# A change to a kernel

A Trainium2 kernel in raw Bass. Each change is traced through the code before it is run; then its result is given, and at the end why.

## The inputs

From the reference program:

~~~python
kernel_name = 'mk_conv_attn_hybrid_d2_conv_nhwc128_r4_824e5c'
~~~

The reference program's inputs, by name, type and shape:

~~~text
x: float32 [16, 16, 16, 32]
L0_conv_w_qkv: float32 [32, 384]
L0_conv_w_out: float32 [128, 32]
L0_conv_b_out: float32 [32]
L0_conv_g_ln: float32 [32]
L0_conv_b_ln: float32 [32]
L1_attn_Wq: float32 [32, 32]
L1_attn_Wk: float32 [32, 32]
L1_attn_Wv: float32 [32, 32]
L1_ffn_W: float32 [32, 32]
L1_ffn_V: float32 [32, 32]
L1_ffn_gamma: float32 [32]
L1_ffn_beta: float32 [32]
~~~

## The kernel

This version passes the check below. Parts that the changes do not touch are left out, as marked.

~~~python
from contextlib import ExitStack
import numpy as np
import concourse.bass as bass
from concourse import mybir
ALU = mybir.AluOpType
ACT = mybir.ActivationFunctionType
F32 = mybir.dt.float32
BF16 = mybir.dt.bfloat16
I32 = mybir.dt.int32
AX_X = mybir.AxisListType.X
P = 128
def conv_attn_rnn(nc, x, w_qkv, w_out, b_out, g_ln, b_ln, w_q, w_k, w_v, w_ffn, v_ffn, gamma, beta, out):
    B, HH, WW, C = x.shape
    T = HH * WW
    G = P // C
    R = B // G
    HALVES = T // P
    HEADS = w_out.shape[0] // C
    TW = HALVES * P
    TB = G * HALVES
    ATTN_SCALE = float(C) ** -0.5
    MASKED = -1e30
    EPS = 1e-5
    assert (P, G, R, HALVES, HEADS) == (128, 4, 4, 2, 4)
    STRIDE = 4
    CHUNKS = T // STRIDE
    WARM = 11
    LEAD = -(-WARM // STRIDE)
    STEPS = WARM + STRIDE
    CHAINS = 2
    RPC = R // CHAINS
    FIRST = 0.5
    AGREE = 2.0 ** -20
    with ExitStack() as ctx:
        def sb(name, shape, dt=F32):
            return ctx.enter_context(nc.sbuf_tensor(name, shape, dt))
        def sem(name):
            return ctx.enter_context(nc.semaphore(name))
        pair = [ctx.enter_context(nc.psum_tensor(f"pair{i}", [P, 2, 512], F32)) for i in range(2)]
        bank = [pair[i // 2][:, i % 2] for i in range(4)]
        bank += [ctx.enter_context(nc.psum_tensor(f"bank{i}", [P, 512], F32)) for i in range(4, 6)]
        opair = ctx.enter_context(nc.psum_tensor("pair3", [P, 2, 512], F32))
        bank += [opair[:, 0], opair[:, 1]]
        x_tok = sb("x_tok", [P, HALVES, R, G, C])
        wqk4 = sb("wqk4", [P, 2 * P])
        wqk4_b = sb("wqk4_b", [P, 2 * P], BF16)
        wout_sb = sb("wout_sb", [P, C])
        wout_sum = sb("wout_sum", [P, 1])
        wout_c = sb("wout_c", [P, C])
        wout_bd = sb("wout_bd", [P, HEADS, C])
        wv_t = sb("wv_t", [P, 2, 2, C])
        proj = sb("proj", [P, HEADS, 4 * C + 2])
        brow = sb("brow", [P, C])
        bsum = sb("bsum", [P, 1])
        gln_bc = sb("gln_bc", [P, C])
        bln_bc = sb("bln_bc", [P, C])
# ... lines 57 to 65 left out
        idle_b = sb("idle_b", [P, 512], BF16)
        ident = sb("ident", [P, P])
        ident_b = sb("ident_b", [P, P], BF16)
        perm = sb("perm", [P, STRIDE, P // STRIDE])
# ... lines 70 to 120 left out
        t2 = sb("t2", [P, R, G * HALVES, C])
        tn2T = sb("tn2T", [P, R, TW])
        wxT = sb("wxT", [P, R, TW])
# ... lines 124 to 127 left out
        wxn = sb("wxn", [P, STRIDE, R, CHUNKS])
        ys = sb("ys", [P, STRIDE, R, CHUNKS])
        warm = sb("warm", [P, WARM, R, CHUNKS + LEAD])
        resid = eqk[:, 0, 0:CHAINS, :].rearrange("p n (m g c) -> p n m g c", m=STRIDE, g=G)
        out_tok = sb("out_tok", [P, CHAINS, G, STRIDE, C])
        diff = eqk[:, 1, 0, 0:R * (CHUNKS - 1)].rearrange("p (r j) -> p r j", r=R)
        worst = sb("worst", [P, 2])
# ... lines 135 to 224 left out
        s_wxn = sem("s_wxn")
        s_pre = [sem(f"s_pre{c}") for c in range(CHAINS)]
        s_y = [sem(f"s_y{c}") for c in range(CHAINS)]
        s_yT = sem("s_yT")
        s_res = [sem(f"s_res{c}") for c in range(CHAINS)]
        s_diff = sem("s_diff")
        s_fin = sem("s_fin")
        s_stored = sem("s_stored")
        s_worst = sem("s_worst")
        s_votes = sem("s_votes")
        s_flag = sem("s_flag")
        s_mm = sem("s_mm")
        s_state = sem("s_state")
        s_kept = sem("s_kept")
        def place(s):
            at = (s - WARM) // STRIDE
            return (s - WARM) % STRIDE, at, max(0, -at)
        def step_by_step(engine):
            engine.wait_ge(s_flag, 1)
            return engine.If(engine.value_load(again[0:1, 0:1], min_val=0, max_val=P) > 0)
        xbank = [bank[4], bank[5], bank[6], bank[5]]
        assert R == 4
        tbank = [bank[4], bank[5], bank[6], bank[6]]
        gbank = [bank[4], bank[4], bank[4], bank[5]]
        vbank = [bank[7], bank[7], bank[7], bank[5]]
        wbank = [bank[6], bank[4], bank[6], bank[4]]
        ybank = [bank[4], bank[7]]
        zbank = [bank[2 * (STEPS % 2)], bank[2 * (STEPS % 2) + 1]]
        vote_bank = bank[2 * ((STEPS + 1) % 2)]
        def part(c, s):
            return bank[2 * (s % 2) + c][:, 0:RPC * CHUNKS].rearrange("p (r j) -> p r j", r=RPC)
        def heads_of(r):
            return z4[:, r].rearrange("p k n -> p (k n)").rearrange("p (i f n) -> p i f n", i=2, f=2)
        def neg_bank(r):
            return bank[7] if r == 0 else bank[5]
        def store(engine, half, time):
            for c in range(CHAINS):
                r = c * RPC + half
                engine.wait_ge(s_fin, time * CHAINS + c + 1)
                engine.dma_start(out.rearrange("b q (j m) c -> (q j) b (m c)", m=STRIDE)[:, G * r:G * (r + 1)],
                                 out_tok[half * CHUNKS:(half + 1) * CHUNKS, c].rearrange("p g m c -> p g (m c)"))\
                    .then_inc(s_stored, 16)
        block = ctx.enter_context(nc.Block())
        @block.sync
        def _(sp):
            def load(r):
                for h in range(HALVES):
                    sp.dma_start(x_tok[:, h, r],
                                 x.rearrange("b (h q) w c -> h (q w) b c", h=HALVES)[h, :, G * r:G * (r + 1)])\
                        .then_inc(s_x[r], 16)
            load(0)
            sp.dma_start(w_raw[:, 0:3 * P], w_qkv).then_inc(s_wraw, 16)
            load(1)
            load(2)
            sp.dma_start(wout_sb[:], w_out).then_inc(s_wout, 16)
            sp.dma_start(brow[:], b_out.partition_broadcast(P)).then_inc(s_wout, 16)
            load(3)
            sp.dma_start(gln_bc[:], g_ln.partition_broadcast(P)).then_inc(s_lnp, 16)
            sp.dma_start(bln_bc[:], b_ln.partition_broadcast(P)).then_inc(s_lnp, 16)
            for n, w in enumerate((w_q, w_k, w_v, w_ffn, v_ffn)):
                sp.dma_start(w_raw[:, 3 * P + n * C:3 * P + (n + 1) * C], w).then_inc(s_wsmall, 16)
            for n, w in enumerate((gamma, beta)):
                at = 3 * P + 5 * C + n
                sp.dma_start(w_raw[:, at:at + 1], w.rearrange("(c a) -> c a", a=1)).then_inc(s_wsmall, 16)
            def residual_out(r):
                if r < 2:
                    sp.wait_ge(s_t2, r + 1)
                else:
                    sp.wait_ge(s_sqin_l, r - 1)
                for h in range(HALVES):
                    at = (r % RPC) * CHUNKS + h * (CHUNKS // 2)
                    sp.dma_start(resid[at:at + CHUNKS // 2, r // RPC].rearrange("j m g c -> j m (g c)"),
                                 t2[:, r, h * G:(h + 1) * G].rearrange("p g c -> p (g c)")).then_inc(s_res[r // RPC], 16)
            residual_out(0)
            residual_out(1)
            residual_out(2)
            residual_out(3)
            store(sp, 0, 0)
            with step_by_step(sp):
                store(sp, 0, 1)
                sp.wait_ge(s_stored, 2 * 16 * R)
            sp.wait_ge(s_stored, 16 * R)
        @block.gpsimd
        def _(pool):
            count = [0]
            def link(ins):
                count[0] += 1
                ins.then_inc(s_pool, 1)
                pool.wait_ge(s_pool, count[0])
            def select(t, op, fill, base, pattern, mult=1):
                return pool.affine_select(out=t, in_=t, compare_op=op, fill=fill, base=base,
                                          pattern=pattern, channel_multiplier=mult)
            link(pool.memset(ident[:], 0.0))
            select(ident[:], ALU.not_equal, 1.0, 0, [[-1, P]]).then_inc(s_ident, 1)
            link(pool.memset(rep_id[:], 0.0))
            select(rep_id[:], ALU.not_equal, 1.0, 0, [[0, G], [-1, C]]).then_inc(s_ident, 1)
            link(pool.memset(halfneg[:], -0.5))
            def block_diagonal():
                link(pool.memset(blockmask[:], 1.0))
                link(select(blockmask[:], ALU.is_ge, 0.0, 0, [[-C, HEADS], [0, C]]))
                select(blockmask[:], ALU.is_ge, 0.0, C - 1, [[C, HEADS], [0, C]], -1).then_inc(s_const, 1)
            def gn_cast(r):
                pool.wait_ge(s_xnT, r + 1)
                pool.tensor_copy(xnT_b[:, r], xnT[:, r]).then_inc(s_xnTb, 1)
            def tnT_cast(r):
                pool.wait_ge(s_tnT, r + 1)
                pool.tensor_copy(tnT_b[:, r], tnT[:, r]).then_inc(s_tnTb, 1)
            def residual_bias(r):
                pool.wait_ge(s_lnp, 32)
                pool.wait_ge(s_x[r], 16 * HALVES)
                pool.tensor_tensor(xb[:, r].rearrange("p (h g) c -> p h g c", h=HALVES), x_tok[:, :, r],
                                   bln_bc[:, None, None, :].broadcast_to([P, HALVES, G, C]), ALU.add).then_inc(s_xb, 1)
            def permutation():
                link(pool.memset(perm[:], 0.0))
                select(perm[:], ALU.not_equal, 1.0, 0, [[-1, STRIDE], [-STRIDE, P // STRIDE]]).then_inc(s_perm, 1)
            def triangles():
                link(pool.memset(mask_ts[:], 0.0))
                link(select(mask_ts[:], ALU.is_ge, MASKED, 0, [[-1, P]]))
                link(pool.memset(mask_st[:], 0.0))
                select(mask_st[:], ALU.is_ge, MASKED, 0, [[1, P]], -1).then_inc(s_tri, 1)
            def values_pad():
                pool.memset(v1[:, :, :, :, C + 1:], 0.0)
                pool.memset(v1[:, :, :, :, C:C + 1], 1.0).then_inc(s_pad, 1)
            def averages():
                link(pool.memset(groupavg[:], 0.0))
                for g in range(G - 1):
                    link(select(groupavg[:], ALU.not_equal, 1.0 / G, -C * g, [[0, G], [-1, C]]))
                select(groupavg[:], ALU.not_equal, 1.0 / G, -C * (G - 1), [[0, G], [-1, C]]).then_inc(s_const, 1)
            def heads(r):
                pool.wait_ge(s_z4, 2 * (r + 1))
                w = heads_of(r)
                link(pool.tensor_tensor(w[:, :, 0], w[:, :, 0], w[:, :, 1], ALU.add))
                w = w[:, :, 0].rearrange("p i (h a n) -> p i h a n", h=HALVES, a=2)
                pool.tensor_tensor(z[:, r].rearrange("p (h i a) c -> p i h a c", h=HALVES, i=2),
                                   w[:, :, :, :, 0:C], w[:, :, :, :, C:2 * C], ALU.add).then_inc(s_z, 1)
            def scale_heads(r):
                pool.wait_ge(s_lnp, 32)
                pool.wait_ge(s_z, r + 1)
                link(pool.tensor_tensor(zg[:, r], z[:, r], gln_bc[:, None, :].broadcast_to([P, 8, C]), ALU.mult))
            def bc(t):
                return t[:, :, None].broadcast_to([P, G * HALVES, C])
            def residual_in(r):
                pool.wait_ge(s_xb, r + 1)
                pool.wait_ge(s_rs[0], r + 1)
                link(pool.tensor_tensor(zg[:, r], zg[:, r], bc(ln_rs[:, 0, r]), ALU.mult))
                pool.tensor_tensor(t1[:, r], zg[:, r], xb[:, r], ALU.add).then_inc(s_t1, 1)
            def add_attention(r):
                pool.wait_ge(s_attn, r + 1)
                pool.tensor_tensor(t2[:, r], attn[:, r], t1[:, r], ALU.add).then_inc(s_t2, 1)
            def center_2(r):
                pool.wait_ge(s_mean, r + 1)
                pool.tensor_tensor(tc[:, 1, r], t2[:, r], bc(ln_mean[:, 2, r]), ALU.subtract).then_inc(s_sqin[2], 1)
            def normalize_2(r):
                pool.wait_ge(s_ve[2], r + 1)
                link(pool.tensor_tensor(ln_rs[:, 2, r], ln_ve[:, 2, r], halfneg[:], ALU.pow))
                pool.tensor_tensor(tn[:, 1, r].rearrange("p h g c -> p (h g) c"), tc[:, 1, r], bc(ln_rs[:, 2, r]),
                                   ALU.mult).then_inc(s_tn[1], 1)
            block_diagonal()
            averages()
# ... lines 384 to 418 left out
            for c in range(CHAINS):
                rr = slice(c * RPC, (c + 1) * RPC)
                pool.wait_ge(s_y[c], STEPS)
                pool.tensor_tensor(diff[:, rr], warm[:, WARM - 1, rr, 1:CHUNKS], ys[:, STRIDE - 1, rr, 0:CHUNKS - 1],
                                   ALU.subtract).then_inc(s_diff, 1)
            with step_by_step(pool):
                with pool.Fori(0, CHUNKS) as j:
                    pool.wait_ge(s_state, (j + 1) * STRIDE + 1)
                    pool.tensor_copy(ys[:, :, :, bass.ds(j, 1)],
                                     state[:].rearrange("p r m -> p m r")[:, :, :, None]).then_inc(s_kept, 1)
        @block.scalar
        def _(act):
            def evac(dst, src, ready, n, done):
                act.wait_ge(ready, n)
                act.copy(dst, src).then_inc(done, 1)
            act.preload_act_table_set("natural_log_exp_and_others")
            def wqk_cast():
                evac(wqk4_b[:], bank[0][:, 0:2 * P], s_rep, 1, s_wqkb)
            def wqk_out():
                evac(wqk4[:], bank[0][:, 0:2 * P], s_rep, 1, s_wqk4)
            def sel_out_qk():
                act.wait_ge(s_rows32, 1)
                n = HALVES * HEADS
                act.copy(sel_q[:].rearrange("p h e c -> p (h e) c"), rows32[:, 0:n, None].broadcast_to([P, n, C]))
                act.copy(sel_k[:], rows32[:, n:n + 1].broadcast_to([P, P])).then_inc(s_sel, 1)
            def sel_out_s():
                act.wait_ge(s_rows32, 1)
                act.copy(sel_s[:], rows32[:, 0:HALVES, None].broadcast_to([P, HALVES, P])).then_inc(s_sel, 1)
            def gn_cast(r):
                act.wait_ge(s_xnT, r + 1)
                act.copy(xnT_b[:, r], xnT[:, r]).then_inc(s_xnTb, 1)
            def gn(r):
                act.wait_ge(s_gnve, r + 1)
                act.activation(gn_log[:, r:r + 1], gn_mv[:, r, 1:2], ACT.Ln, bias=eps_c[:, 0:1]).then_inc(s_gnlog, 1)
                act.wait_ge(s_gnlog, r + 1)
                act.activation(gn_rs[:, r:r + 1], gn_log[:, r:r + 1], ACT.Exp, scale=-0.5).then_inc(s_gnrs, 1)
            def weights_out():
                act.wait_ge(s_wpe, 3)
                act.activation(score_bd[:], bank[7][:, 0:P], ACT.Copy, scale=ATTN_SCALE)
                act.copy(w3_bd[:], bank[7][:, P:4 * P]).then_inc(s_wts, 1)
            def xn1_out(r):
                evac(xn1[:, r, :, :, 0:C], xbank[r][:, 0:256].rearrange("p (h g c) -> p h g c", h=2, g=G),
                     s_xnk, r + 1, s_xn1)
            def exp_a(r, g):
                act.wait_ge(s_qk, r * G + g + 1)
                act.activation(eqk[:, r, g], bank[g][:], ACT.Exp).then_inc(s_expA, 1)
            def square(n, src, r):
                if n == 2 and r >= 2:
                    act.wait_ge(s_sqin_l, r - 1)
                else:
                    act.wait_ge(s_sqin[n], r + 1)
                act.activation(sq[:, n % 2, r], src[:, r], ACT.Square).then_inc(s_sq[n], 1)
            def square_z(r):
                act.wait_ge(s_z, r + 1)
                act.activation(sq[:, 0, r], z[:, r], ACT.Square).then_inc(s_sq[0], 1)
            def gram_out(r):
                evac(gram[:, r].rearrange("p b n -> p (b n)"), gbank[r][:, 0:2 * P], s_gram, r + 1, s_gramS)
            def tnT_out(r):
                evac(tnT[:, r], tbank[r][:, 0:TW], s_T, r + 1, s_tnT)
            def uTb_out(r):
                evac(uT_b[:, r], bank[4][:, 0:TW], s_u, r + 1, s_uTb)
            def uT_out(r):
                evac(uT[:, r], bank[4][:, 0:TW], s_u, r + 1, s_uT)
            def v1_out(r):
                evac(v1[:, r, :, :, 0:C], bank[4][:, 256:512].rearrange("p (h g c) -> p h g c", h=2, g=G),
                     s_u, r + 1, s_v1)
            def values_out(r):
                evac(pvT[:, r], vbank[r][:].rearrange("p (b t) -> p b t", b=2), s_pv, 2 * (r + 1), s_pvT)
            def exp_b(r, g):
                act.wait_ge(s_st, r * G + g + 1)
                if g == 0:
                    act.wait_ge(s_out, 2 * (r + 1))
                act.activation(probsT[:, r, g], bank[g][:, 0:3 * P], ACT.Exp).then_inc(s_expB, 1)
            def tn2T_out(r):
                evac(tn2T[:, r], wbank[r][:, 0:TW], s_T2, r + 1, s_tn2T)
            def ffn_out(r):
                if r == R - 1:
                    act.wait_ge(s_bnst, R)
                evac(wxT[:, r], wbank[r][:, 0:TW], s_wx, r + 1, s_wxS)
            logs = [0]
            def rstd(n, r):
                act.wait_ge(s_ve[n], r + 1)
                act.activation(ln_log[:, n, r], ln_sum[:, n, r], ACT.Ln, bias=eps_c[:, 0:1], scale=1.0 / C).then_inc(s_log, 1)
                logs[0] += 1
                act.wait_ge(s_log, logs[0])
                act.activation(ln_rs[:, n, r], ln_log[:, n, r], ACT.Exp, scale=-0.5).then_inc(
                    s_rs_l if n == 2 else s_rs[n], 1)
            def square_1(r):
                square(1, tc[:, 0], r)
            def square_2(r):
                square(2, tc[:, 1], r)
            def small4_out():
                evac(small4[:], bank[7][:, 0:5 * C + 2], s_rep, 2, s_small4)
# ... lines 512 to 609 left out
            tn2T_out(3)
            ffn_out(2)
            ffn_out(3)
            act.activation(table_in[:], halfneg[:, 0:1], ACT.Sigmoid)
            for s in range(STEPS):
                m, at, j0 = place(s)
                for c in range(CHAINS):
                    rr = slice(c * RPC, (c + 1) * RPC)
                    dst = warm[:, s, rr, j0:CHUNKS] if s < WARM else ys[:, s - WARM, rr, :]
                    if s == 0:
                        if c == 0:
                            act.wait_ge(s_rows, 2)
                        act.wait_ge(s_bnsc, 1)
                        act.wait_ge(s_wxS, R)
                        act.activation(warm[:, 0, rr, j0:j0 + CHUNKS].rearrange("p r (h j) -> p r h j", h=HALVES),
                                       wxT[:, rr].rearrange("p r (h m j) -> p m r h j", h=HALVES, m=STRIDE)[:, m],
                                       ACT.Sigmoid, bias=bn_sc[:, 7:8], scale=bn_sc[:, 4:5]).then_inc(s_y[c], 1)
                        continue
                    else:
                        act.wait_ge(s_pre[c], s)
                        src = part(c, s)[:, :, j0:]
                    act.activation(dst, src, ACT.Sigmoid).then_inc(s_y[c], 1)
            store(act, 1, 0)
            with step_by_step(act):
                with act.Fori(0, CHUNKS) as j:
                    act.wait_ge(s_kept, j + 1)
                    for m in range(STRIDE):
                        act.wait_ge(s_mm, j * STRIDE + (m + 1))
                        act.activation(state[:, :, m], bank[m % 4][:, 0:R], ACT.Sigmoid).then_inc(s_state, 1)
                store(act, 1, 1)
        @block.vector
        def _(dve):
            count = [0]
            def link(ins):
                count[0] += 1
                ins.then_inc(s_dve, 1)
                dve.wait_ge(s_dve, count[0])
            dve.memset(idle_b[:], 1.0).then_inc(s_idle, 1)
            dve.memset(max_b16[:], 0.0)
            dve.memset(smax_b[:], 0.0)
            dve.memset(ones_f[:], 1.0)
            dve.memset(xn1[:, :, :, :, C:], 1.0)
            dve.memset(eps_c[:], EPS)
            dve.memset(wv_t[:], 0.0)
            dve.memset(proj[:], 0.0).then_inc(s_rows, 1)
            dve.wait_ge(s_rows, 1)
            dve.wait_ge(s_ident, 1)
            dve.tensor_copy(ident_b[:], ident[:])
            link(dve.tensor_scalar(negid_b[:], ident[:], -1.0, None, ALU.mult))
            dve.tensor_reduce(rows32[:], ident[:].rearrange("p (g c) -> p c g", g=G), AX_X, ALU.max).then_inc(s_rows32, 1)
            def gn_stats_of(r):
                dve.wait_ge(s_xT, r + 1)
                link(dve.bn_stats(gn_stats[:, r], xbank[r][:, 0:TW]))
                dve.bn_aggr(gn_mv[:, r], gn_stats[:, r]).then_inc(s_gnve, 1)
            def gn_apply(r):
                dve.wait_ge(s_gnrs, r + 1)
                dve.tensor_scalar(xnT[:, r], xbank[r][:, 0:TW], gn_mv[:, r, 0:1], gn_rs[:, r:r + 1],
                                  ALU.subtract, ALU.mult).then_inc(s_xnT, 1)
            def weights_1():
                dve.wait_ge(s_const, 1)
                dve.wait_ge(s_wout, 32)
                link(dve.tensor_reduce(wout_sum[:], wout_sb[:], AX_X, ALU.add))
                link(dve.tensor_scalar(wout_sum[:], wout_sum[:], 1.0 / C, None, ALU.mult))
                link(dve.tensor_scalar(wout_c[:], wout_sb[:], wout_sum[:, 0:1], ATTN_SCALE, ALU.subtract, ALU.mult))
                dve.tensor_tensor(wout_bd[:], wout_c[:, None, :].broadcast_to([P, HEADS, C]), blockmask[:],
                                  ALU.mult).then_inc(s_wprep, 1)
            def bias_rows():
                dve.wait_ge(s_const, 1)
                dve.wait_ge(s_wout, 32)
                for b in range(2):
                    dve.tensor_tensor(ctxo[:, b, :, 2 * C:2 * C + 2],
                                      blockmask[:, 0:2, 0:1].rearrange("p h o -> p o h").broadcast_to([P, G, 2]),
                                      blockmask[:, 2:4, 0:1].rearrange("p h o -> p o h").broadcast_to([P, G, 2]), ALU.add)
                link(dve.tensor_reduce(bsum[:], brow[:], AX_X, ALU.add))
                link(dve.tensor_scalar(bsum[:], bsum[:], 1.0 / C, None, ALU.mult))
                for a in range(2):
                    at = 2 * C * a + C
# ... lines 687 to 690 left out
            def weights_2():
                dve.wait_ge(s_wpe, 1)
                dve.tensor_copy(wv_t[:, :, 0, :], bank[7][:, None, 0:C].broadcast_to([P, 2, C])).then_inc(s_wev, 1)
            def weights_3():
                dve.wait_ge(s_wpe, 2)
# ... lines 696 to 701 left out
            def weights_4():
                dve.wait_ge(s_small4, 1)
                dve.tensor_tensor(small_bd[:], small4[:, 0:5 * C].rearrange("p (n c) -> p n c", n=5)[:, :, None, :]
                                  .broadcast_to([P, 5, G, C]), blockmask[:, None].broadcast_to([P, 5, G, C]),
                                  ALU.mult).then_inc(s_wprep, 1)
            def recurrence_start():
                dve.wait_ge(s_small4, 1)
                link(dve.tensor_reduce(vsum[:, 0:1], small4[:, 4 * C:5 * C], AX_X, ALU.add))
                dve.scalar_tensor_tensor(out=vsum[:, 1:2], in0=vsum[:, 0:1], scalar=FIRST, in1=bet4,
                                         op0=ALU.mult, op1=ALU.add)
                dve.memset(warm[:, :, :, 0:LEAD], 0.0).then_inc(s_rows, 1)
            def max_a(r, i):
                dve.wait_ge(s_maxA, r * G + 2 * i + 2)
                dve.tensor_reduce(max_b16[:, r, 2 * i:2 * i + 2, 0:HALVES * HEADS],
                                  pair[i][:, :, 0:256].rearrange("p g (n d) -> p g n d", d=C), AX_X, ALU.max)
                dve.tensor_reduce(max_b16[:, r, 2 * i:2 * i + 2, HALVES * HEADS], pair[i][:, :, 256:512],
                                  AX_X, ALU.max).then_inc(s_redA, 1)
            def shift_a(r):
                dve.wait_ge(s_negA, r + 1)
                dve.tensor_copy(ashift[:, r], neg_bank(r)[:, 384:]).then_inc(s_shA, 1)
            def contexts(r):
# ... lines 723 to 728 left out
                dve.tensor_tensor(ctxo[:, r % 2, :, 0:2 * C].rearrange("p (b a) n -> p b a n", b=2),
                                  m[:, :, 0:4 * C].rearrange("p b (a n) -> p b a n", a=2),
                                  rk[:, :, :, None].broadcast_to([P, 2, 2, 2 * C]), ALU.mult).then_inc(s_ctxS, 1)
            def heads(r, i):
                dve.wait_ge(s_out, 2 * r + i + 1)
# ... lines 734 to 736 left out
                dve.tensor_tensor(heads_of(r)[:, i].rearrange("p f (k s c) -> p f k s c", k=4, s=2),
                                  o[:, :, :, 0:2 * C].rearrange("p f k (s c) -> p f k s c", s=2),
                                  rq[:, :, :, :, None].broadcast_to([P, 2, 4, 2, C]), ALU.mult).then_inc(s_z4, 1)
            def bc(t):
                return t[:, :, None].broadcast_to([P, G * HALVES, C])
# ... lines 742 to 748 left out
            def mean(n, src, r):
                link(dve.tensor_reduce(ln_mean[:, n, r], src[:, r], AX_X, ALU.add))
                return dve.tensor_scalar(ln_mean[:, n, r], ln_mean[:, n, r], 1.0 / C, None, ALU.mult)
            def center(n, src, r, done):
                link(dve.tensor_reduce(ln_mean[:, n, r], src[:, r], AX_X, ALU.add))
                dve.scalar_tensor_tensor(out=tc[:, n - 1, r], in0=bc(ln_mean[:, n, r]), scalar=-1.0 / C, in1=src[:, r],
                                         op0=ALU.mult, op1=ALU.add).then_inc(done, 1)
            def normalize(n, r):
                if n == 2:
                    dve.wait_ge(s_rs_l, r - 1)
                else:
                    dve.wait_ge(s_rs[n], r + 1)
                dve.tensor_tensor(tn[:, n - 1, r].rearrange("p h g c -> p (h g) c"), tc[:, n - 1, r],
                                  bc(ln_rs[:, n, r]), ALU.mult).then_inc(s_tn_l if n == 2 else s_tn[0], 1)
            def gain(r):
                dve.wait_ge(s_t1, r + 1)
                center(1, t1, r, s_sqin[1])
            def max_b(r, i):
                dve.wait_ge(s_maxB, r * G + 2 * i + 2)
                dve.tensor_reduce(smax_b[:, r, 2 * i:2 * i + 2, 0], pair[i][:, :, 0:P], AX_X, ALU.max)
                dve.tensor_reduce(smax_b[:, r, 2 * i:2 * i + 2, 1], pair[i][:, :, P:3 * P],
                                  AX_X, ALU.max).then_inc(s_redB, 1)
            def shift_b(r):
                dve.wait_ge(s_negB, r + 1)
                dve.tensor_copy(sshift[:, r], bank[5 if r else 7][:, 0:P]).then_inc(s_shB, 1)
            def attend(r):
                dve.wait_ge(s_pvk, r + 1)
                pv = vbank[r][:].rearrange("p (k n) -> p k n", n=2 * C)
                link(dve.reciprocal(psum_r[:, r], pv[:, :, C]))
                dve.tensor_tensor(attn[:, r], pv[:, :, 0:C], bc(psum_r[:, r]), ALU.mult).then_inc(s_attn, 1)
            def add_attention(r):
                dve.wait_ge(s_attn, r + 1)
                link(dve.tensor_tensor(t2[:, r], attn[:, r], t1[:, r], ALU.add))
            def gain_2(r):
                center(2, t2, r, s_sqin_l)
            def mean_2(r):
                dve.wait_ge(s_t2, r + 1)
                mean(2, t2, r).then_inc(s_mean, 1)
            def wx_stats(r):
                dve.wait_ge(s_wx if r == R - 1 else s_wxS, r + 1)
                dve.bn_stats(bn_stats[:, r], wbank[r][:, 0:TW] if r == R - 1 else wxT[:, r]).then_inc(s_bnst, 1)
            gn_stats_of(0)
            weights_2()
# ... lines 792 to 877 left out
            dve.scalar_tensor_tensor(out=bn_mv[:, 1:2], in0=bn_mv[:, 0:1], scalar=bn_mv[:, 0:1], in1=bn_mv[:, 1:2],
                                     op0=ALU.mult, op1=ALU.add).then_inc(s_bnin, 1)
            dve.wait_ge(s_bnp, 1)
            dve.tensor_scalar(bn_sc[:, 2:3], bank[5][:, 0:1], -1.0, None, ALU.mult)
            link(dve.tensor_scalar(bn_sc[:, 3:4], bank[5][:, 1:2], EPS, None, ALU.add))
            dve.scalar_tensor_tensor(out=bn_sc[:, 0:1], in0=bank[5][:, 0:1], scalar=bn_sc[:, 2:3],
                                     in1=bn_sc[:, 3:4], op0=ALU.mult, op1=ALU.add).then_inc(s_bnve, 1)
            dve.wait_ge(s_bnrs, 1)
            link(dve.tensor_tensor(bn_sc[:, 4:5], bn_sc[:, 1:2], gam4, ALU.mult))
            dve.scalar_tensor_tensor(out=bn_sc[:, 7:8], in0=bn_sc[:, 4:5], scalar=bn_sc[:, 2:3], in1=vsum[:, 1:2],
                                     op0=ALU.mult, op1=ALU.add).then_inc(s_bnsc, 1)
            dve.scalar_tensor_tensor(out=bn_sc[:, 6:7], in0=bn_sc[:, 4:5], scalar=bn_sc[:, 2:3], in1=bet4,
                                     op0=ALU.mult, op1=ALU.add).then_inc(s_bnsc, 1)
            dve.wait_ge(s_bnsc, 2)
            dve.wait_ge(s_wxS, R)
            def input_of(m):
                dve.tensor_scalar(wxn[:, m].rearrange("p r (h j) -> p r h j", h=HALVES),
                                  wxT[:].rearrange("p r (h m j) -> p m r h j", h=HALVES, m=STRIDE)[:, m],
                                  bn_sc[:, 4:5], bn_sc[:, 6:7], ALU.mult, ALU.add).then_inc(s_wxn, 1)
            def seed_1():
                m, at, j0 = place(1)
                half = CHUNKS // HALVES
                for h in range(HALVES):
                    lo, hi = max(h * half, j0 + at), min((h + 1) * half, CHUNKS + at)
                    ins = dve.tensor_scalar(
                        pair[1][:, :, 0:RPC * CHUNKS].rearrange("p c (r j) -> p c r j", r=RPC)[:, :, :, lo - at:hi - at],
                        wxT[:].rearrange("p (c r) (h m j) -> p m c r h j", c=CHAINS, h=HALVES, m=STRIDE)
                        [:, m, :, :, h, lo - h * half:hi - h * half],
                        bn_sc[:, 4:5], bn_sc[:, 6:7], ALU.mult, ALU.add)
                ins.then_inc(s_seed, 1)
            def seed(s):
                m, at, j0 = place(s)
                if s <= STRIDE + 1:
                    dve.wait_ge(s_wxn, min(s - 1, STRIDE))
                if s >= 3:
                    for c in range(CHAINS):
                        dve.wait_ge(s_y[c], s - 1)
                dve.tensor_copy(pair[s % 2][:, :, 0:RPC * CHUNKS].rearrange("p c (r j) -> p c r j", r=RPC)[:, :, :, j0:],
                                wxn[:, m].rearrange("p (c r) j -> p c r j", c=CHAINS)[:, :, :, j0 + at:CHUNKS + at])\
                    .then_inc(s_seed, 1)
            dve.wait_ge(s_full, 1)
            seed_1()
            for s in range(2, STRIDE + 2):
                input_of(place(s)[0])
                seed(s)
            dve.memset(state[:, :, STRIDE - 1:], 0.0).then_inc(s_state, 1)
            for s in range(STRIDE + 2, STEPS):
                seed(s)
            def residual(time, c, ms, at):
                dve.wait_ge(s_yT, 2 * CHAINS * time + at)
                dve.wait_ge(s_res[c], 16 * RPC * HALVES)
                yt = ybank[c] if ms.start == 0 else zbank[c]
                return dve.tensor_tensor(out_tok[:, c, :, ms].rearrange("p g m c -> p m g c"),
                                         yt[:, ms.start * P:ms.stop * P].rearrange("p (m g c) -> p m g c", g=G, c=C),
                                         resid[:, c, ms], ALU.add)
            def residuals(time):
                for c in range(CHAINS):
                    residual(time, c, slice(0, STRIDE - 1), c + 1)
                for c in range(CHAINS):
                    residual(time, c, slice(STRIDE - 1, STRIDE), CHAINS + c + 1).then_inc(s_fin, 1)
            residuals(0)
            dve.wait_ge(s_diff, CHAINS)
            link(dve.tensor_tensor(diff[:], diff[:], diff[:], ALU.mult))
            link(dve.tensor_reduce(worst[:, 0:1], diff[:].rearrange("p r j -> p (r j)"), AX_X, ALU.max))
            dve.tensor_scalar(worst[:, 1:2], worst[:, 0:1], -1.0, None, ALU.is_gt).then_inc(s_worst, 1)
            dve.wait_ge(s_votes, 1)
            dve.tensor_copy(again[:], vote_bank[0:1, 0:1]).then_inc(s_flag, 1)
            with step_by_step(dve):
                dve.wait_ge(s_stored, 16 * R)
                residuals(1)
        @block.tensor
        def _(pe):
            def rows(t, g):
                return t[C * g:C * (g + 1)]
            def awake(at):
                pe.matmul(bank[at][:], idle_b[:, 0:P], idle_b[:], start=True, stop=True)
            rep = rep_id[:].rearrange("p g c -> p (g c)")
            def x_in(r):
                pe.wait_ge(s_x[r], 16 * HALVES)
                if r == 0:
                    pe.wait_ge(s_ident, 2)
                if r == 3:
                    pe.wait_ge(s_xn1, 2)
                for h in range(HALVES):
                    ins = pe.transpose(xbank[r][:, h * P:(h + 1) * P], x_tok[:, h, r].rearrange("p g c -> p (g c)"),
                                       ident[:])
                ins.then_inc(s_xT, 1)
            def x_back(r):
                pe.wait_ge(s_xnT, r + 1)
                for h in range(HALVES):
                    ins = pe.transpose(xbank[r][:, h * P:(h + 1) * P], xnT[:, r, h * P:(h + 1) * P], ident[:])
                ins.then_inc(s_xnk, 1)
            def qk_weights():
                pe.wait_ge(s_wraw, 16)
                pe.matmul(bank[0][:, 0:2 * P], rep, w_raw[:, 0:2 * P], start=True, stop=True).then_inc(s_rep, 1)
            def value_weights():
                pe.wait_ge(s_wraw, 16)
                pe.wait_ge(s_ident, 2)
                pe.transpose(bank[7][:, 0:C], w_raw[:, 2 * P:3 * P], ident[0:C, 0:C]).then_inc(s_wpe, 1)
            def projection():
                pe.wait_ge(s_wev, 1)
                pe.wait_ge(s_shA, 1)
                pe.wait_ge(s_wprep, 1)
                pe.matmul(bank[7][:, 0:P], wv_t[:].rearrange("p a b c -> p (a b c)"), wout_bd[:].rearrange("p h c -> p (h c)"),
                          start=True, stop=True).then_inc(s_wpe, 1)
            def small_rows():
                pe.wait_ge(s_wsmall, 16 * 7)
                pe.wait_ge(s_wev, 2)
                pe.matmul(bank[7][:, 0:5 * C + 2], rep, w_raw[:, 3 * P:], start=True, stop=True).then_inc(s_rep, 1)
            def small_blocks():
                pe.wait_ge(s_wprep, 2)
                bd = [small_bd[:, n].rearrange("p g c -> p (g c)") for n in range(5)]
                pe.matmul(bank[7][:, 0:P], bd[0], bd[1], start=True, stop=True)
                for n in range(3):
                    ins = pe.transpose(bank[7][:, (n + 1) * P:(n + 2) * P], bd[2 + n], ident[:])
                ins.then_inc(s_wpe, 1)
            def max_a(r, i):
# ... lines 995 to 1005 left out
                for g in gs:
                    pe.matmul(bank[g][:, 256:512], rows(wqk4_b, g)[:, P:2 * P], rows(xnT_b, g)[:, r, :],
                              start=True, stop=True).then_inc(s_maxA, 1)
            def neg_a(r):
                if r == 0:
# ... lines 1011 to 1020 left out
            def queries(r, i):
                pe.wait_ge(s_redA, 2 * r + i + 1)
                for g in (2 * i, 2 * i + 1):
                    pe.matmul(bank[g][:, 0:256], rows(wqk4, g)[:, 0:P], rows(xnT, g)[:, r, :],
                              start=True, stop=True)
            def keys(r, i):
                for h in range(HALVES):
                    for g in (2 * i, 2 * i + 1):
                        pe.matmul(bank[g][:, 256 + h * P:256 + (h + 1) * P], rows(xnT, g)[:, r, h * P:(h + 1) * P],
                                  rows(wqk4, g)[:, P:2 * P], start=False, stop=True, skip_group_check=True)
            def shifts_a(r, i):
# ... lines 1032 to 1039 left out
                for g in gs:
                    pe.matmul(bank[g][:, 256:512].rearrange("p (h n) -> p h n", h=HALVES), rows(sel_k, g)[:],
                              rows(ashift, g)[:, r, None, :].broadcast_to([C, HALVES, P]),
                              start=False, stop=True, skip_group_check=True).then_inc(s_qk, 1)
            def grams(r, b):
                if r == 0:
# ... lines 1046 to 1151 left out
            def masks(r, i):
                for g in (2 * i, 2 * i + 1):
                    for ks in range(HALVES):
                        pe.matmul(bank[g][:, 256 * ks:256 * ks + P], ident_b[:], mask_st[:],
                                  start=False, stop=True, skip_group_check=True)
# ... lines 1157 to 1208 left out
            def ffn(r):
                pe.wait_ge(s_tn2T, r + 1)
                pe.matmul(wbank[r][:, 0:TW], wT_bd, tn2T[:, r], start=True, stop=True).then_inc(s_wx, 1)
            pe.wait_ge(s_idle, 1)
            awake(7)
# ... lines 1214 to 1356 left out
            turn_2(3)
            ffn(2)
            ffn(3)
            pe.wait_ge(s_const, 2)
            pe.wait_ge(s_bnin, 1)
            pe.matmul(bank[5][:, 0:2], groupavg[:].rearrange("p g c -> p (g c)"), bn_mv[:],
                      start=True, stop=True).then_inc(s_bnp, 1)
            awake(0)
            awake(1)
            awake(2)
            awake(3)
            awake(0)
            awake(1)
            awake(2)
            pe.matmul(bank[3][:], idle_b[:, 0:P], idle_b[:], start=True, stop=True).then_inc(s_full, 1)
            def back_of(c, m, to):
                return pe.transpose(to[:, m * P:(m + 1) * P],
                                    ys[:, m, c * RPC:(c + 1) * RPC].rearrange("p r j -> p (r j)"), ident[:])
            def early_back(c, time):
                if time:
                    pe.wait_ge(s_fin, CHAINS)
                else:
                    pe.wait_ge(s_y[c], STEPS - 1)
                for m in range(STRIDE - 1):
                    ins = back_of(c, m, ybank[c])
                ins.then_inc(s_yT, 1)
            def back(time):
                if time:
                    for c in range(CHAINS):
                        early_back(c, time)
                for c in range(CHAINS):
                    if not time:
                        pe.wait_ge(s_y[c], STEPS)
                    back_of(c, STRIDE - 1, zbank[c]).then_inc(s_yT, 1)
            for s in range(1, STEPS):
                j0 = place(s)[2]
                for c in range(CHAINS):
                    rr = slice(c * RPC, (c + 1) * RPC)
                    src = warm[:, s - 1, rr, j0:CHUNKS] if s <= WARM else ys[:, s - 1 - WARM, rr, :]
                    pe.wait_ge(s_seed, s)
                    pe.wait_ge(s_y[c], s)
                    pe.matmul(part(c, s)[:, :, j0:], vT_bd, src, start=False, stop=True,
                              skip_group_check=True).then_inc(s_pre[c], 1)
                    if s + 1 == STEPS:
                        early_back(c, 0)
            back(0)
            pe.wait_ge(s_worst, 1)
            pe.matmul(vote_bank[0:1, 0:1], worst[:, 1:2], ones_f[:], start=True, stop=True).then_inc(s_votes, 1)
            with step_by_step(pe):
                with pe.Fori(0, CHUNKS) as j:
                    for m in range(STRIDE):
                        pe.matmul(bank[m % 4][:, 0:R], ident[:], wxn[:, m, :, bass.ds(j, 1)], start=True, stop=False)
                        pe.wait_ge(s_state, j * STRIDE + (m + 1))
                        pe.matmul(bank[m % 4][:, 0:R], vT_bd, state[:, :, (m + STRIDE - 1) % STRIDE],
                                  start=False, stop=True).then_inc(s_mm, 1)
                pe.wait_ge(s_kept, CHUNKS + 1)
                back(1)
_INS = ["x", "L0_conv_w_qkv", "L0_conv_w_out", "L0_conv_b_out", "L0_conv_g_ln", "L0_conv_b_ln", "L1_attn_Wq",
        "L1_attn_Wk", "L1_attn_Wv", "L1_ffn_W", "L1_ffn_V", "L1_ffn_gamma", "L1_ffn_beta"]
def kernel(**inputs):
    import concourse.bacc as _bacc
    from concourse.bass_utils import run_bass_kernel_spmd as _run
    nc = _bacc.Bacc("TRN2", target_bir_lowering=False, num_devices=1)
    arrays, args = {}, []
    for name in _INS:
        a = np.ascontiguousarray(inputs[name])
        arrays[f"in_{name}_dram"] = a
        args.append(nc.dram_tensor(f"in_{name}_dram", a.shape, mybir.dt.from_np(a.dtype), kind="ExternalInput").ap())
    shape = np.asarray(inputs["x"]).shape
    args.append(nc.dram_tensor("out_0_dram", shape, F32, kind="ExternalOutput").ap())
    conv_attn_rnn(nc, *args)
    r = _run(nc, [arrays], core_ids=[0])
    return r.results[0]["out_0_dram"]
~~~

## The check

Each version is built for the chip and then run in the instruction-level simulator with its race detector on. The run must end, and the outputs must be finite and agree with the reference within bounds. A version can fail by a data race, a semaphore race, a deadlock, NaN or inf, wrong values, a read of memory that it has not written, or a refusal by the build. The simulator fills memory that was never written with NaN and refuses most reads of bytes that still belong to an earlier tile.

## Change 1, to the kernel above

~~~diff
--- before.py
+++ after.py
@@ -248,22 +248,23 @@
         gbank = [bank[4], bank[4], bank[4], bank[5]]
         vbank = [bank[7], bank[7], bank[7], bank[5]]
         wbank = [bank[6], bank[4], bank[6], bank[4]]
-        ybank = [bank[4], bank[7]]
-        zbank = [bank[2 * (STEPS % 2)], bank[2 * (STEPS % 2) + 1]]
         vote_bank = bank[2 * ((STEPS + 1) % 2)]
         def part(c, s):
             return bank[2 * (s % 2) + c][:, 0:RPC * CHUNKS].rearrange("p (r j) -> p r j", r=RPC)
+        def turned(m):
+            if m < STRIDE - 1:
+                return opair[:, :, m * P:(m + 1) * P]
+            return pair[STEPS % 2][:, :, 0:P]
         def heads_of(r):
             return z4[:, r].rearrange("p k n -> p (k n)").rearrange("p (i f n) -> p i f n", i=2, f=2)
         def neg_bank(r):
             return bank[7] if r == 0 else bank[5]
-        def store(engine, half, time):
-            for c in range(CHAINS):
-                r = c * RPC + half
-                engine.wait_ge(s_fin, time * CHAINS + c + 1)
-                engine.dma_start(out.rearrange("b q (j m) c -> (q j) b (m c)", m=STRIDE)[:, G * r:G * (r + 1)],
-                                 out_tok[half * CHUNKS:(half + 1) * CHUNKS, c].rearrange("p g m c -> p g (m c)"))\
-                    .then_inc(s_stored, 16)
+        by_chunk = out.rearrange("(f b) q (j m) k -> f (q j) b m k", f=RPC, m=STRIDE)
+        def store(engine, f, ms, n):
+            engine.wait_ge(s_fin, n)
+            engine.dma_start(by_chunk[f, :, :, ms].rearrange("j b m k -> j b (m k)"),
+                             out_tok[f * CHUNKS:(f + 1) * CHUNKS, :, :, ms].rearrange("j c g m k -> j (c g) (m k)"))\
+                .then_inc(s_stored, 16)
         block = ctx.enter_context(nc.Block())
         @block.sync
         def _(sp):
@@ -292,17 +293,20 @@
                 else:
                     sp.wait_ge(s_sqin_l, r - 1)
                 for h in range(HALVES):
-                    at = (r % RPC) * CHUNKS + h * (CHUNKS // 2)
-                    sp.dma_start(resid[at:at + CHUNKS // 2, r // RPC].rearrange("j m g c -> j m (g c)"),
-                                 t2[:, r, h * G:(h + 1) * G].rearrange("p g c -> p (g c)")).then_inc(s_res[r // RPC], 16)
+                    at = (r // CHAINS) * CHUNKS + h * (CHUNKS // 2)
+                    sp.dma_start(resid[at:at + CHUNKS // 2, r % CHAINS].rearrange("j m g c -> j m (g c)"),
+                                 t2[:, r, h * G:(h + 1) * G].rearrange("p g c -> p (g c)")).then_inc(s_res[r % CHAINS], 16)
             residual_out(0)
             residual_out(1)
             residual_out(2)
             residual_out(3)
-            store(sp, 0, 0)
+            store(sp, 0, slice(0, 2), 1)
+            store(sp, 1, slice(0, 2), 1)
+            store(sp, 0, slice(2, STRIDE), 2)
             with step_by_step(sp):
-                store(sp, 0, 1)
-                sp.wait_ge(s_stored, 2 * 16 * R)
+                store(sp, 0, slice(0, STRIDE), 3)
+                store(sp, 1, slice(0, STRIDE), 3)
+                sp.wait_ge(s_stored, 16 * (R + 2))
             sp.wait_ge(s_stored, 16 * R)
         @block.gpsimd
         def _(pool):
@@ -622,21 +626,20 @@
                         act.wait_ge(s_bnsc, 1)
                         act.wait_ge(s_wxS, R)
                         act.activation(warm[:, 0, rr, j0:j0 + CHUNKS].rearrange("p r (h j) -> p r h j", h=HALVES),
-                                       wxT[:, rr].rearrange("p r (h m j) -> p m r h j", h=HALVES, m=STRIDE)[:, m],
+                                       wxT[:].rearrange("p (r c) (h m j) -> p m c r h j", c=CHAINS, h=HALVES, m=STRIDE)[:, m, c],
                                        ACT.Sigmoid, bias=bn_sc[:, 7:8], scale=bn_sc[:, 4:5]).then_inc(s_y[c], 1)
                         continue
                     else:
                         act.wait_ge(s_pre[c], s)
                         src = part(c, s)[:, :, j0:]
                     act.activation(dst, src, ACT.Sigmoid).then_inc(s_y[c], 1)
-            store(act, 1, 0)
+            store(act, 1, slice(2, STRIDE), 2)
             with step_by_step(act):
                 with act.Fori(0, CHUNKS) as j:
                     act.wait_ge(s_kept, j + 1)
                     for m in range(STRIDE):
                         act.wait_ge(s_mm, j * STRIDE + (m + 1))
                         act.activation(state[:, :, m], bank[m % 4][:, 0:R], ACT.Sigmoid).then_inc(s_state, 1)
-                store(act, 1, 1)
         @block.vector
         def _(dve):
             count = [0]
@@ -901,7 +904,7 @@
                     lo, hi = max(h * half, j0 + at), min((h + 1) * half, CHUNKS + at)
                     ins = dve.tensor_scalar(
                         pair[1][:, :, 0:RPC * CHUNKS].rearrange("p c (r j) -> p c r j", r=RPC)[:, :, :, lo - at:hi - at],
-                        wxT[:].rearrange("p (c r) (h m j) -> p m c r h j", c=CHAINS, h=HALVES, m=STRIDE)
+                        wxT[:].rearrange("p (r c) (h m j) -> p m c r h j", c=CHAINS, h=HALVES, m=STRIDE)
                         [:, m, :, :, h, lo - h * half:hi - h * half],
                         bn_sc[:, 4:5], bn_sc[:, 6:7], ALU.mult, ALU.add)
                 ins.then_inc(s_seed, 1)
@@ -913,7 +916,7 @@
                     for c in range(CHAINS):
                         dve.wait_ge(s_y[c], s - 1)
                 dve.tensor_copy(pair[s % 2][:, :, 0:RPC * CHUNKS].rearrange("p c (r j) -> p c r j", r=RPC)[:, :, :, j0:],
-                                wxn[:, m].rearrange("p (c r) j -> p c r j", c=CHAINS)[:, :, :, j0 + at:CHUNKS + at])\
+                                wxn[:, m].rearrange("p (r c) j -> p c r j", c=CHAINS)[:, :, :, j0 + at:CHUNKS + at])\
                     .then_inc(s_seed, 1)
             dve.wait_ge(s_full, 1)
             seed_1()
@@ -921,30 +924,32 @@
                 input_of(place(s)[0])
                 seed(s)
             dve.memset(state[:, :, STRIDE - 1:], 0.0).then_inc(s_state, 1)
-            for s in range(STRIDE + 2, STEPS):
+            for s in range(STRIDE + 2, STEPS - 1):
                 seed(s)
-            def residual(time, c, ms, at):
-                dve.wait_ge(s_yT, 2 * CHAINS * time + at)
+            def residual(m, c, ready):
+                dve.wait_ge(s_yT, ready)
+                return dve.tensor_tensor(out_tok[:, c, :, m], turned(m)[:, c].rearrange("p c (g k) -> p c g k", g=G),
+                                         resid[:, c, m], ALU.add)
+            both = slice(0, CHAINS)
+            for c in range(CHAINS):
                 dve.wait_ge(s_res[c], 16 * RPC * HALVES)
-                yt = ybank[c] if ms.start == 0 else zbank[c]
-                return dve.tensor_tensor(out_tok[:, c, :, ms].rearrange("p g m c -> p m g c"),
-                                         yt[:, ms.start * P:ms.stop * P].rearrange("p (m g c) -> p m g c", g=G, c=C),
-                                         resid[:, c, ms], ALU.add)
-            def residuals(time):
-                for c in range(CHAINS):
-                    residual(time, c, slice(0, STRIDE - 1), c + 1)
-                for c in range(CHAINS):
-                    residual(time, c, slice(STRIDE - 1, STRIDE), CHAINS + c + 1).then_inc(s_fin, 1)
-            residuals(0)
+            residual(0, both, 1)
+            seed(STEPS - 1)
+            residual(1, both, 2).then_inc(s_fin, 1)
+            residual(2, both, 3)
+            residual(3, slice(0, 1), 4)
+            residual(3, slice(1, 2), 5).then_inc(s_fin, 1)
             dve.wait_ge(s_diff, CHAINS)
-            link(dve.tensor_tensor(diff[:], diff[:], diff[:], ALU.mult))
-            link(dve.tensor_reduce(worst[:, 0:1], diff[:].rearrange("p r j -> p (r j)"), AX_X, ALU.max))
-            dve.tensor_scalar(worst[:, 1:2], worst[:, 0:1], -1.0, None, ALU.is_gt).then_inc(s_worst, 1)
+            link(dve.tensor_reduce(worst[:, 0:1], diff[:].rearrange("p r j -> p (r j)"), AX_X, ALU.max,
+                                   apply_absolute_value=True))
+            dve.tensor_scalar(worst[:, 1:2], worst[:, 0:1], AGREE, None, ALU.is_gt).then_inc(s_worst, 1)
             dve.wait_ge(s_votes, 1)
             dve.tensor_copy(again[:], vote_bank[0:1, 0:1]).then_inc(s_flag, 1)
             with step_by_step(dve):
                 dve.wait_ge(s_stored, 16 * R)
-                residuals(1)
+                for m in range(STRIDE):
+                    ins = residual(m, both, 5 + m + 1)
+                ins.then_inc(s_fin, 1)
         @block.tensor
         def _(pe):
             def rows(t, g):
@@ -1369,25 +1374,8 @@
             awake(1)
             awake(2)
             pe.matmul(bank[3][:], idle_b[:, 0:P], idle_b[:], start=True, stop=True).then_inc(s_full, 1)
-            def back_of(c, m, to):
-                return pe.transpose(to[:, m * P:(m + 1) * P],
-                                    ys[:, m, c * RPC:(c + 1) * RPC].rearrange("p r j -> p (r j)"), ident[:])
-            def early_back(c, time):
-                if time:
-                    pe.wait_ge(s_fin, CHAINS)
-                else:
-                    pe.wait_ge(s_y[c], STEPS - 1)
-                for m in range(STRIDE - 1):
-                    ins = back_of(c, m, ybank[c])
-                ins.then_inc(s_yT, 1)
-            def back(time):
-                if time:
-                    for c in range(CHAINS):
-                        early_back(c, time)
-                for c in range(CHAINS):
-                    if not time:
-                        pe.wait_ge(s_y[c], STEPS)
-                    back_of(c, STRIDE - 1, zbank[c]).then_inc(s_yT, 1)
+            def back(m, c):
+                return pe.transpose(turned(m)[:, c], ys[:, m, c * RPC:(c + 1) * RPC].rearrange("p r j -> p (r j)"), ident[:])
             for s in range(1, STEPS):
                 j0 = place(s)[2]
                 for c in range(CHAINS):
@@ -1397,20 +1385,30 @@
                     pe.wait_ge(s_y[c], s)
                     pe.matmul(part(c, s)[:, :, j0:], vT_bd, src, start=False, stop=True,
                               skip_group_check=True).then_inc(s_pre[c], 1)
-                    if s + 1 == STEPS:
-                        early_back(c, 0)
-            back(0)
+                if s > WARM:
+                    for c in range(CHAINS):
+                        ins = back(s - WARM - 1, c)
+                    ins.then_inc(s_yT, 1)
+            for c in range(CHAINS):
+                pe.wait_ge(s_y[c], STEPS)
+                back(STRIDE - 1, c).then_inc(s_yT, 1)
             pe.wait_ge(s_worst, 1)
             pe.matmul(vote_bank[0:1, 0:1], worst[:, 1:2], ones_f[:], start=True, stop=True).then_inc(s_votes, 1)
             with step_by_step(pe):
                 with pe.Fori(0, CHUNKS) as j:
                     for m in range(STRIDE):
-                        pe.matmul(bank[m % 4][:, 0:R], ident[:], wxn[:, m, :, bass.ds(j, 1)], start=True, stop=False)
+                        pe.matmul(bank[m % 4][:, 0:R].rearrange("p (c r o) -> p c r o", c=CHAINS, o=1), ident[:],
+                                  wxn[:, m].rearrange("p (r c) j -> p c r j", c=CHAINS)[:, :, :, bass.ds(j, 1)],
+                                  start=True, stop=False)
                         pe.wait_ge(s_state, j * STRIDE + (m + 1))
                         pe.matmul(bank[m % 4][:, 0:R], vT_bd, state[:, :, (m + STRIDE - 1) % STRIDE],
                                   start=False, stop=True).then_inc(s_mm, 1)
                 pe.wait_ge(s_kept, CHUNKS + 1)
-                back(1)
+                pe.wait_ge(s_fin, 2)
+                for m in range(STRIDE):
+                    for c in range(CHAINS):
+                        ins = back(m, c)
+                    ins.then_inc(s_yT, 1)
 _INS = ["x", "L0_conv_w_qkv", "L0_conv_w_out", "L0_conv_b_out", "L0_conv_g_ln", "L0_conv_b_ln", "L1_attn_Wq",
         "L1_attn_Wk", "L1_attn_Wv", "L1_ffn_W", "L1_ffn_V", "L1_ffn_gamma", "L1_ffn_beta"]
 def kernel(**inputs):
~~~

### Trace

1. The diff, hunk by hunk.
   - Helpers: `ybank` (banks 4, 7) and `zbank` go. `turned(m)` is `opair` (banks 6, 7) columns 128m to 128m+127 for m = 0..2, and `pair[1]` (banks 2, 3) columns 0:128 for m = 3. `store` takes `f`, `ms` and an `s_fin` count.
   - SP: `residual_out` addresses `r // CHAINS` and `r % CHAINS`. Three stores come first, then two in the fallback, with total 16 * (R + 2).
   - ACT: the step 0 source is re-indexed, and there is one store.
   - DVE: `seed_1` and `seed` are re-indexed. `seed(14)` moves behind `residual(0)`. There are per-m residuals, an absolute max and threshold `AGREE`.
   - PE: `back(m, c)` runs inside the step loop from s = 12. The fallback operand and its final transposes change.

2. Constants: CHUNKS = 64, WARM = 11, STEPS = 15, CHAINS = 2, RPC = 2, C = 32, G = 4. Is the new order of r consistent? `"p (r c)"` gives r = 2f + c, so slot c * 2 + f of `warm` and `ys` holds row 2f + c. Step 0, `seed_1` and `seed` all use that split. `resid` takes r = 0, 1, 2, 3 at (f, c) = (0,0), (0,1), (1,0), (1,1). Output batch 4r + g = 8f + 4c + g matches `"(f b)"` with b = (c g). Consistent.

3. Are the store operands regular? `by_chunk` merges (q j): one q is WW/4 steps of four pixels, so the strides join. In `out_tok` the order [c, g, m, k] lets (c g) and (m k) merge even for a sliced m. Both sides are [64, 8, 64], of equal size.

4. Counts.
   - `s_res[c]`: two rows, two halves, 16 each, giving 64 = `16 * RPC * HALVES`.
   - `s_stored`: three stores on SP and one on ACT give 64 = `16 * R`. The fallback adds two, giving 96 = 16 * 6.
   - `s_fin`: 1 at `residual(1, both, 2)`, 2 at the last `residual(3, ...)`, 3 in the fallback.
   - `s_yT`: 1, 2, 3 at s = 12, 13, 14, then 4 and 5. The fallback gives 6 to 9, and `5 + m + 1` asks exactly for those.

5. Can the DVE order deadlock? `residual(0, both, 1)` sits before `seed(14)` and needs `s_yT` = 1. PE gives that at s = 12, which needs `s_seed` ≥ 12 and `s_y[c]` ≥ 12, and seeds to 13 precede the residual on DVE. `seed(14)` needs `s_y[c]` ≥ 13, from ACT step 12, which needs `s_pre[c]` ≥ 12. No cycle. `s_res` comes from SP transfers gated on `s_t2` and `s_sqin_l`, which come earlier.

6. First writes to the new bank 6: its printed late user is `ffn(2)`, read by `ffn_out(2)`. PE reaches `back(0, 0)` only past `s_y[c]` ≥ 12, and ACT issues those sigmoids after `act.wait_ge(s_wxS, R)`. Bank 6 is free by then. Bank 7's earlier DVE readers precede the seeds that PE waits for. (The other users of these banks lie partly in left-out lines of `turn`, `turn_2` and others; nothing is claimed about them.)

7. Banks 2 and 3 for m = 3: they last held `part(c, 13)`, read by ACT step 13. `back(3, c)` waits `s_y[c]` ≥ 15. DVE `residual(3, slice(0, 1), 4)` reads bank 2 while PE may write bank 3, which are different banks. This pair is split with care.

8. Is `opair` split with the same care? Facts for the loop:
   - s = 12: after both matmuls PE writes `turned(0)`, columns 0:128 of banks 6 and 7, and `s_yT` becomes 1.
   - s = 13: PE waits `s_seed` ≥ 13 and `s_y[c]` ≥ 13, runs the matmuls, then writes columns 128:256 of the same two banks.
   - s = 14: PE waits `s_seed` ≥ 14 and `s_y[c]` ≥ 14, then writes columns 256:384.
   - DVE: `seed(13)`, then `residual(0, both, 1)` reading columns 0:128 of banks 6 and 7 on all partitions, then `seed(14)`, then `residual(1, both, 2)`.

9. What keeps the PE write at s = 13 behind the DVE read of `residual(0)`? `s_seed` = 13 is posted by `seed(13)`, which DVE issues before `residual(0)`. `s_y[c]` = 13 comes from ACT step 12, which waits only for `s_pre[c]` ≥ 12. Neither follows `residual(0)`. Its first trailing signal is the increment of `seed(14)`, and PE asks for that one step later, at s = 14. So `back(1, c)` and `residual(0)` are unordered.

10. They touch different columns; does that excuse them? The Trainium skill's PSUM page says two engines on one bank and one 32-partition quadrant at once raise `PSUM_COLLISION`, whether they touch the same bytes or disjoint columns, and that the guard must be by bank and quadrant. Both accesses span all 128 partitions, so all quadrants coincide. The kernel shows the same discipline elsewhere: `ffn_out(3)` holds an ACT read of bank 4 behind DVE's `bn_stats` read with `act.wait_ge(s_bnst, R)`, two reads that could only conflict as a bank.

11. Is an overlap reachable in time? After the matmuls of s = 12, ACT runs two sigmoids of 128 columns while PE runs two transposes. DVE then reads 2 * 128 = 256 elements per partition. By the skill's VectorE cost row for PSUM sources, that is about (120 + 256) / 0.96, near 390 ns. PE needs only the second sigmoid and two short matmuls before `back(1, 0)`. The windows are comparable, so overlap is likely, and nothing prevents it.

12. The next pair: `residual(1)` follows `seed(14)` on DVE and reads banks 6 and 7. PE's `back(2, c)` at s = 14 waits for `s_seed` = 14 and `s_y` = 14, both reachable before `residual(1)` finishes. The same fault again. In the fallback, transposes for m = 0, 1, 2 run without a wait against residuals reading those banks, a third instance if that branch is taken.

13. Remaining places. The threshold moves from -1.0, which every square exceeds, to `AGREE` on the absolute difference. The fallback therefore becomes conditional, and both paths balance their counts. `apply_absolute_value=True` is a new keyword for `tensor_reduce`; no printed line confirms or denies it. The fallback matmul's output [P, 2, 2, 1] matches its source `[:, :, :, ds(j, 1)]`. VectorE residuals have one PSUM input, within the skill's limit of one tensor input from PSUM.

14. Weighing: addressing, counts and progress hold. The fault met first is PE's `back(1, c)` into banks 6 and 7 at s = 13 against DVE's `residual(0, both, 1)`, with no semaphore between them, on the main path of every run. A race report for that PSUM bank is the forecast. What could save the version is a detector that judges only overlapping bytes. A lesser alternative is a refusal of the new keyword.

Verdict before the run: it fails with a data race (chance of passing: 14 in 100).

### Result

The version failed with a data race.

~~~text
PsumBankConflict: PSUM bank conflict (core 0): PE WRITE(pair3) and the earlier DVE READ(pair3) both use PSUM bank 6, partitions 0-31, and nothing orders them: the earlier instruction is DVE instruction #186 and engine PE is only synchronized with DVE instructions through #185.
Prior Instruction I-998 : DVE TensorTensor wait:S[s_yT]>=1 out=[dt.float32@out_tok_set:[[1024, 128], [128, 8], [1, 32]]] in=[dt.float32@pair3_set:[[1024, 128], [512, 2], [1, 128]], dt.float32@eqk_set:[[8192, 128], [512, 2], [1, 128]]] op=AluOpType.add 
Current Instruction I-1975 :  PE Matmult out=[dt.float32@pair3_set+128:[[1024, 128], [1, 128]]] in=[dt.float32@ident_set:[[128, 128], [1, 128]], dt.float32@ys_set+256:[[1024, 128], [1, 128]]] start_tensor_calc=True stop_tensor_calc=True is_transpose=True tile_size=(128, 128) tile_position=(0, 0) 
~~~

## Trying a fix

Steps 9 and 10 found this: I-998 is `residual(0, both, 1)`, DVE #186, reading bank 6; I-1975, offset +128, is `back(1, 0)`. PE is synchronized only through #185. Step 12's two other places need the same ordering, so each bank-sharing transpose must wait for the preceding residual.

~~~diff
--- before.py
+++ after.py
@@ -237,4 +237,5 @@
         s_state = sem("s_state")
         s_kept = sem("s_kept")
+        s_turned = sem("s_turned")
         def place(s):
             at = (s - WARM) // STRIDE
@@ -934,5 +935,5 @@
             for c in range(CHAINS):
                 dve.wait_ge(s_res[c], 16 * RPC * HALVES)
-            residual(0, both, 1)
+            residual(0, both, 1).then_inc(s_turned, 1)
             seed(STEPS - 1)
             residual(1, both, 2).then_inc(s_fin, 1)
@@ -950,4 +951,6 @@
                 for m in range(STRIDE):
                     ins = residual(m, both, 5 + m + 1)
+                    if m < STRIDE - 2:
+                        ins.then_inc(s_turned, 1)
                 ins.then_inc(s_fin, 1)
         @block.tensor
@@ -1387,4 +1390,8 @@
                               skip_group_check=True).then_inc(s_pre[c], 1)
                 if s > WARM:
+                    if s == WARM + 2:
+                        pe.wait_ge(s_turned, 1)
+                    if s == WARM + 3:
+                        pe.wait_ge(s_fin, 1)
                     for c in range(CHAINS):
                         ins = back(s - WARM - 1, c)
@@ -1407,4 +1414,6 @@
                 pe.wait_ge(s_fin, 2)
                 for m in range(STRIDE):
+                    if 0 < m < STRIDE - 1:
+                        pe.wait_ge(s_turned, m + 1)
                     for c in range(CHAINS):
                         ins = back(m, c)
~~~

`back(1, c)` now follows `residual(0)`, and `back(2, c)` follows `residual(1)`, which posts `s_fin` = 1. Each residual needs only the preceding `s_yT` count, so no cycle arises. In the fallback `s_turned` reaches 2 and 3, as the waits ask. `back(3, c)` uses banks 2 and 3 and needs no wait on `residual(2)`. The remaining risk is a hidden fault in the reordered stores or the now conditional fallback. Chance of passing: 87 in 100.

The patched version passed the check.

The run confirms the new order on the main path; it does not show whether the fallback branch ran, and the patched version was not run on a chip. The patch cures the fault, giving up the overlap of PE's next transposes with those DVE reads. The forecast's "needs only" is false: `residual(1)` also stands behind `seed(STEPS - 1)` with its `s_y[c]` waits, and all residuals behind `s_res[c]`. No cycle follows.

## Why change 1 failed

The deciding rule is from the Trainium skill's PSUM page: accesses of two engines conflict by bank and quadrant, even at disjoint columns.

In the passing kernel `early_back` wrote all three transposes of a chain into that chain's own bank before `s_yT`, and PE wrote it again only after `s_fin`.

A chip is exposed too: the skill page reports `PSUM_COLLISION`, with wrong data for colliding readers (this kernel on a chip: not run).

The trace in hindsight. Steps 8 to 10 decided it and hold. Step 3's size [64, 8, 64] fits the four main-path stores; the two fallback stores, with `slice(0, STRIDE)`, are [64, 8, 128] on both sides, still equal.

Two doubts are settled: the detector reports two engines on one bank and the same partitions although their bytes do not overlap (step 14), and the build accepts `apply_absolute_value=True` (step 13), which the patched version keeps.

Step 12's further instances are not in the message. The patched version orders each: m = 2 waits for `s_fin` 1, and in the fallback m = 1 and m = 2 wait for `s_turned` 2 and 3. The fallback transposes for m = 0, which step 12 lists too, already stood behind `s_fin` 2 and needed nothing more. Step 11's timing is an estimate, and no run measured it. Step 6 left bank users in left-out lines open.

To carry over. When a batch of PSUM writes is split so that a reader starts after the first piece, check that each later piece either goes to another bank or quadrant, or is ordered after the reader's access, directly or through other signals; disjoint columns of one bank and quadrant do not separate two engines.
